# A change to a kernel

A Trainium2 kernel in raw Bass. Each change is traced through the code before it is run; then its result is given, and at the end why.

## The inputs

From the reference program:

~~~python
kernel_name = 'mk_gnn_ffn_d1_gnn_r32_29fac0'
~~~

The reference program's inputs, by name, type and shape:

~~~text
x: float32 [3125, 256]
src: int32 [50000]
dst: int32 [50000]
edge_weight: float32 [50000]
L0_gnn_W: float32 [256, 256]
L0_gnn_b: float32 [256]
L0_ffn_sW1: float32 [256, 256]
L0_ffn_sb1: float32 [256]
L0_ffn_sW2: float32 [256, 128]
L0_ffn_sb2: float32 [128]
L0_ffn_sW3: float32 [128, 256]
L0_ffn_sb3: float32 [256]
L0_ffn_eW1: float32 [4, 256, 128]
L0_ffn_eb1: float32 [4, 128]
L0_ffn_eW2: float32 [4, 128, 64]
L0_ffn_eb2: float32 [4, 64]
L0_ffn_eW3: float32 [4, 64, 256]
L0_ffn_eb3: float32 [4, 256]
L0_ffn_gW: float32 [256, 4]
L0_ffn_gb: float32 [4]
~~~

## The kernel

This version passes the check below. Parts that the changes do not touch are left out, as marked.

~~~python
from contextlib import ExitStack
import concourse.bass as bass
from concourse import mybir
P = 128
F32 = mybir.dt.float32
BF16 = mybir.dt.bfloat16
I32 = mybir.dt.int32
ALU = mybir.AluOpType
ACT = mybir.ActivationFunctionType
AX_X = mybir.AxisListType.X
LN_EPS = 1e-5
N_NODES, N_EDGES, D = 3125, 50000, 256
KD = D // P
N_TILES = -(-N_NODES // P)
TAIL = N_NODES - (N_TILES - 1) * P
PAIR = 2 * P
N_PAIRS = N_NODES // PAIR
N_CHUNKS = -(-N_EDGES // P)
TAIL_EDGES = N_EDGES - (N_CHUNKS - 1) * P
STEP = 8
BATCH = 8
PER_PAIR = PAIR // STEP
BATCHES = PER_PAIR // BATCH
COLS = -(-N_CHUNKS // BATCH) * BATCH
MARGIN = 32
WINDOW = STEP + 2 * MARGIN
LAST_CHUNKS = N_CHUNKS - N_PAIRS * PER_PAIR
E = 4
H1 = 6
GEN = 4
assert N_EDGES == N_NODES * P // STEP and LAST_CHUNKS <= BATCH and COLS % GEN == 0
def build(nc, x, src, src_tail, dst, dst_tail, wgt, wgt_tail, gnn_wt, gnn_b, sw1, ew1, b1,
          sw2, ew2, b2, sw3, ew3, b3, gate_w, gate_b, out, force_general=False):
    table = nc.dram_tensor("normalised_rows", [N_NODES, D], F32)
    with ExitStack() as ctx:
        def sb(name, shape, dt=F32):
            return ctx.enter_context(nc.sbuf_tensor(name, shape, dt))
        def bank(name):
            return ctx.enter_context(nc.psum_tensor(name, [P, 512], F32))
        def sem(name):
            return ctx.enter_context(nc.semaphore(name))
        x_sb = sb("x_sb", [P, N_TILES, D])
        xn_all = sb("xn_all", [P, N_TILES, D])
        stats0 = sb("stats0", [P, N_TILES, 6])
        mv0 = sb("mv0", [P, N_TILES, 2])
        std0 = sb("std0", [P, N_TILES])
        rstd0 = sb("rstd0", [P, N_TILES])
        shift0 = sb("shift0", [P, N_TILES])
        eps = sb("eps", [P, 1])
        src_all = sb("src_all", [P, COLS], I32)
        dst_i = sb("dst_i", [P, COLS], I32)
        dst_f = sb("dst_f", [P, COLS])
        rel_all = sb("rel_all", [P, COLS])
        w_all = sb("w_all", [P, COLS])
# ... lines 55 to 59 left out
        src_now = sb("src_now", [P, 2, PER_PAIR], I32)
        rel_now = sb("rel_now", [P, 2, PER_PAIR])
        w_now = sb("w_now", [P, 2, PER_PAIR])
        rows = sb("rows", [P, PER_PAIR, D])
# ... lines 64 to 66 left out
        before = sb("before", [P, E, E])
# ... lines 68 to 70 left out
        gnn_wt_sb = sb("gnn_wt_sb", [P, KD, D])
        gnn_b_sb = sb("gnn_b_sb", [P, D])
        sw1_sb = sb("sw1_sb", [P, KD, D])
        ew1_sb = sb("ew1_sb", [P, KD, E, P])
        b1_sb = sb("b1_sb", [P, H1])
        sw2_sb = sb("sw2_sb", [P, KD, P])
        ew2_sb = sb("ew2_sb", [P, E, P])
        b2_sb = sb("b2_sb", [P, 3])
        sw3_sb = sb("sw3_sb", [P, D])
        ew3_sb = sb("ew3_sb", [P, 2, D])
        b3_sb = sb("b3_sb", [E + 1, D])
        gate_w_sb = sb("gate_w_sb", [P, KD, E])
        gate_b_sb = sb("gate_b_sb", [P, E])
        agg_sb = sb("agg_sb", [P, KD, PAIR])
        x1 = sb("x1", [P, 2, D])
        stats = sb("stats", [P, 2, 6])
        mv = sb("mv", [P, 2, 2])
        std = sb("std", [P, 2])
        rstd = sb("rstd", [P, 2])
        xn = sb("xn", [P, 2, D])
        xt = sb("xt", [P, KD, PAIR])
# ... lines 92 to 107 left out
        mix = sb("mix", [P, 2, E + 1])
        mix_t = sb("mix_t", [E + 1, PAIR])
        h1 = sb("h1", [P, H1, PAIR])
        h2 = sb("h2", [P, 3, PAIR])
# ... lines 112 to 116 left out
        hid_ps = [bank(f"hid{k}_ps") for k in range(3)]
# ... lines 118 to 121 left out
        def by_half(t):
            return t[:, :].rearrange("p (k n) -> p k n", k=2)
        LG = 0
        MT = P
        s_x = [sem(f"s_x{g}") for g in range(7)]
        s_edges = sem("s_edges")
        s_w = sem("s_w")
        s_pad = sem("s_pad")
        s_const = sem("s_const")
        s_pre = sem("s_pre")
        s_edge = sem("s_edge")
        s_resid = sem("s_resid")
        s_std0 = sem("s_std0")
        s_normed_v = sem("s_normed_v")
        s_normed_a = sem("s_normed_a")
        s_table = sem("s_table")
        s_away = sem("s_away")
        s_away_t = sem("s_away_t")
        s_flag = sem("s_flag")
        s_staged = sem("s_staged")
        s_rows = [sem(f"s_rows{j}") for j in range(PER_PAIR)]
        s_select = [sem(f"s_select{b}") for b in range(BATCHES)]
        s_used = [sem(f"s_used{b}") for b in range(BATCHES)]
        s_summed = sem("s_summed")
        s_agg = sem("s_agg")
        steps_of_pair = (
            "lin x1 stats var std rstd xn turned xt logits h1a h1b l2 h2 mix mix_turned spread mixt mixed end y "
            "logit top low ex total inv gate gtop ahead tied tied_before glow gex order rank kept "
            "ktotal kinv").split()
        s = {n: sem("ffn_" + n) for n in steps_of_pair}
        s_l1 = [sem(f"s_l1_{k}") for k in range(3)]
# ... lines 153 to 160 left out
        groups = [(4 * g, 4) for g in range(6)] + [(N_TILES - 1, 1)]
        N_LOADS = 16
        block = ctx.enter_context(nc.Block())
        def tile_shape(tiles):
            return (2, P, PAIR) if tiles == 2 else (1, TAIL, TAIL)
        @block.sync
        def _(sp):
            for g, (t0, n) in enumerate(groups):
                if n == 4:
                    sp.dma_start(x_sb[:, t0:t0 + n, :],
                                 x[t0 * P:(t0 + n) * P, :].rearrange("(t p) d -> p t d", p=P)
                                 ).then_inc(s_x[g], 16)
                else:
                    sp.dma_start(x_sb[0:TAIL, t0, :], x[t0 * P:N_NODES, :]).then_inc(s_x[g], 16)
            for g, (t0, n) in enumerate(groups):
                sp.wait_ge(s_normed_v, g + 1)
                sp.wait_ge(s_normed_a, min(g + 1, 6))
                if n == 4:
                    sp.dma_start(table[t0 * P:(t0 + n) * P, :].rearrange("(t p) d -> p t d", p=P),
                                 xn_all[:, t0:t0 + n, :]).then_inc(s_table, 16)
                else:
                    sp.dma_start(table[t0 * P:N_NODES, :], xn_all[0:TAIL, t0, :]).then_inc(s_table, 16)
            def store(q, tiles):
                sp.wait_ge(s["y"], q + 1)
                if tiles == 2:
                    sp.dma_start(out[bass.ds(q * PAIR, PAIR), :].rearrange("(t p) d -> p t d", p=P),
                                 y[:, :, :]).then_inc(s_out, 16)
                else:
                    sp.dma_start(out[N_PAIRS * PAIR:N_NODES, :], y[0:TAIL, 0, :]).then_inc(s_out, 16)
            with sp.Fori(0, N_PAIRS) as q:
                store(q, 2)
            store(N_PAIRS, 1)
            sp.wait_ge(s_out, 16 * (N_PAIRS + 1))
        @block.gpsimd
        def _(pool):
# ... lines 196 to 212 left out
            pool.affine_select(out=owner[:, :, :], in_=owner[:, :, :], compare_op=ALU.is_ge,
                               fill=0.0, base=63, pattern=[[-P, 2], [-1, P]],
                               channel_multiplier=64).then_inc(s_const, 1)
            pool.wait_ge(s_table, 16 * len(groups))
            pool.wait_ge(s_flag, 1)
            def gather_pair(i, parity, chunks=PER_PAIR):
                pool.wait_ge(s_staged, i + 1)
                pool.sem_inc(s_held["pool"], 1)
                for j in range(chunks):
                    if j % BATCH == 0 and not (isinstance(i, int) and i == 0):
                        pool.wait_ge(s_used[j // BATCH], i)
                        pool.sem_inc(s_held["pool"], 1)
                    pool.indirect_dma_start(
                        rows[:, j, :], None, table[:, :],
                        bass.IndirectOffsetOnAxis(ap=src_now[:, parity, j:j + 1], axis=0)
                    ).then_inc(s_rows[j], 16)
            with pool.If(pool.value_load(flag[0:1, 0:1], min_val=0, max_val=1)):
                with pool.Fori(0, COLS // GEN) as g:
                    pool.wait_ge(s_gen_idx, g + 1)
                    pool.sem_inc(s_held["pool"], 1)
                    for j in range(GEN):
                        pool.indirect_dma_start(
                            rows[:, j, :], None, table[:, :],
                            bass.IndirectOffsetOnAxis(ap=src_now[:, 0, j:j + 1], axis=0)
                        ).then_inc(s_gen_rows[j], 16)
            with pool.Else():
                gather_pair(0, 0)
                gather_pair(1, 1)
                with pool.Fori(2, N_PAIRS, 2) as i:
                    gather_pair(i, 0)
                    gather_pair(i + 1, 1)
                gather_pair(N_PAIRS, 0, LAST_CHUNKS)
        @block.scalar
        def _(act):
            def load(dst_ap, src_ap, signal=s_w):
                act.dma_start(dst_ap, src_ap).then_inc(signal, 16)
            act.wait_ge(s_pad, 3)
            for whole, tail, to in ((dst, dst_tail, dst_i), (src, src_tail, src_all),
                                    (wgt, wgt_tail, w_all)):
                load(to[:, 0:N_CHUNKS - 1], whole, s_edges)
                load(to[0:TAIL_EDGES, N_CHUNKS - 1:N_CHUNKS], tail, s_edges)
            act.wait_ge(s_pad, 6)
            load(gnn_b_sb[:, :], gnn_b.to_broadcast([P, D]))
            load(gnn_wt_sb[:, :, :], gnn_wt.rearrange("(k p) n -> p k n", p=P))
            load(gate_w_sb[:, :, :], gate_w.rearrange("(k p) n -> p k n", p=P))
            load(gate_b_sb[:, :], gate_b.to_broadcast([P, E]))
            load(sw1_sb[:, :, :], sw1.rearrange("(k p) n -> p k n", p=P))
            load(ew1_sb[:, :, :, :], ew1)
            for e in range(E):
                half = 64 * (e % 2)
                load(ew2_sb[:, e, half:half + 64], ew2[e])
            load(b1_sb[:, :], b1)
            load(sw2_sb[:, :, :], sw2.rearrange("(k p) n -> p k n", p=P))
            load(b2_sb[:, :], b2)
            load(sw3_sb[:, :], sw3)
            load(ew3_sb[:, :, :], ew3)
            load(b3_sb[:, :], b3)
            for g, (t0, n) in enumerate(groups):
                r = P if n == 4 else TAIL
                act.wait_ge(s_pre, 4 * g + 2)
                act.activation(std0[0:r, t0:t0 + n], mv0[0:r, t0:t0 + n, 1], ACT.Sqrt,
                               bias=eps[0:r, :]).then_inc(s_std0, 1)
                if n == 4:
                    act.wait_ge(s_pre, 4 * g + 4)
                    for t in (t0 + 1, t0 + 3):
                        last = act.activation(xn_all[:, t, :], x_sb[:, t, :], ACT.Identity,
                                              bias=shift0[:, t:t + 1], scale=rstd0[:, t:t + 1])
                    last.then_inc(s_normed_a, 1)
            def copy_sums(q, parity, tok=PAIR):
                act.wait_ge(s_summed, q + 1)
                if not (isinstance(q, int) and q == 0):
                    act.wait_ge(s["lin"], q)
                act.activation(agg_sb[:, :, 0:tok], by_half(agg_ps[parity])[:, :, 0:tok],
                               ACT.Copy).then_inc(s_agg, 1)
            def ffn(q, tiles):
# ... lines 288 to 299 left out
                act.activation(ex[0:r, 0:T, :], low[0:r, 0:T, :], ACT.Exp).then_inc(s["ex"], 1)
                if not first:
                    act.wait_ge(s["l2"], q)
                for k in range(2):
                    act.wait_ge(s_l1[k], n)
                    for m in (2 * k, 2 * k + 1):
                        last = act.activation(h1[:, m, 0:tok], by_half(hid_ps[k])[:, m % 2, 0:tok],
                                              ACT.Relu, bias=b1_sb[:, m:m + 1])
                last.then_inc(s["h1a"], 1)
                act.wait_ge(s["glow"], n)
                act.activation(gex[0:r, 0:T, :], glow[0:r, 0:T, :], ACT.Exp).then_inc(s["gex"], 1)
                act.wait_ge(s["l2"], n)
# ... lines 312 to 322 left out
                    ffn(q, 2)
                ffn(N_PAIRS, 1)
            with act.Else():
                copy_sums(0, 0)
                ffn(0, 2)
                with act.Fori(1, N_PAIRS - 1, 2) as q:
                    copy_sums(q, 1)
# ... lines 330 to 337 left out
        def _(pe):
            pe.wait_ge(s_const, 9)
            pe.wait_ge(s_away, 1)
            pe.transpose(mid_ps[0:1, 0:P], away_max[:, :], ident[:, :]).then_inc(s_away_t, 1)
            pe.wait_ge(s_flag, 1)
            pe.wait_ge(s_w, 16 * N_LOADS)
            pe.wait_ge(s_pad, 8)
            def clear(parity):
                return pe.matmul(agg_ps[parity][:, :], zero_l[:, :], zero_r[:, :], start=True,
                                 stop=False, skip_group_check=True)
# ... lines 348 to 361 left out
            def ffn(q, tiles):
# ... lines 363 to 391 left out
                    last.then_inc(s["logits"], 1)
                def layer1(b):
                    if not first:
                        pe.wait_ge(s["h2"] if b < 2 else s["h1b"], q)
                    for m in (2 * b, 2 * b + 1):
                        for k in range(KD):
                            w = sw1_sb[:, k, m * P:(m + 1) * P] if m < 2 else ew1_sb[:, k, m - 2, :]
                            last = pe.matmul(by_half(hid_ps[b])[:, m % 2, 0:tok], w, xt[:, k, 0:tok],
                                             start=(k == 0), stop=(k == KD - 1))
                    last.then_inc(s_l1[b], 1)
                def layer2():
                    pe.wait_ge(s["h1a"], n)
                    pe.wait_ge(s["h1b"], n)
                    for k in range(KD):
                        pe.matmul(shared2_ps[:, 0:tok], sw2_sb[:, k, :], h1[:, k, 0:tok],
                                  start=(k == 0), stop=(k == KD - 1))
# ... lines 408 to 431 left out
                            pe.matmul(o, h2[:, 1 + k, c], ew3_sb[:, k, :], start=False, stop=False)
                        last = pe.matmul(o, mix_t[:, c], b3_sb[:, :], start=False, stop=True)
                    last.then_inc(s["end"], 1)
                return {5: [linear], 10: [turn], 13: [logits, lambda: layer1(0)],
                        14: [lambda: layer1(1)], 15: [lambda: layer1(2)], 18: [layer2],
                        20: [turn_gates], 22: [spread], 26: [layer3]}
            def run(steps):
                for at in sorted(steps):
                    for step in steps[at]:
                        step()
            def pair(i, parity, chunks=PER_PAIR):
                first = isinstance(i, int) and i == 0
                steps = {} if first else ffn(i - 1, 2)
                for j in range(chunks):
                    if j % BATCH == 0:
                        pe.wait_ge(s_select[j // BATCH], i + 1)
                    pe.wait_ge(s_rows[j], 16 * (i + 1))
                    last = add_chunk(j, parity, not first, chunks == PER_PAIR)
                    if STEP * j == MARGIN - STEP and not first:
                        last.then_inc(s_summed, 1)
                    elif j % BATCH == BATCH - 1:
                        last.then_inc(s_used[j // BATCH], 1)
                    if j == chunks - 1 and chunks < PER_PAIR:
                        last.then_inc(s_summed, 1)
                    if j == 26:
                        if not first:
                            pe.wait_ge(s_agg, i)
                        clear(1 - parity)
                    for step in steps.pop(j, []):
                        step()
                run(steps)
# ... lines 463 to 489 left out
                run(ffn(N_PAIRS, 1))
        @block.vector
        def _(dve):
            dve.memset(dst_i[:, N_CHUNKS - 1:COLS], N_NODES - 1).then_inc(s_pad, 1)
            dve.memset(src_all[:, N_CHUNKS - 1:COLS], 0).then_inc(s_pad, 1)
            dve.memset(w_all[:, N_CHUNKS - 1:COLS], 0.0).then_inc(s_pad, 1)
            dve.memset(ew2_sb[:, :, :], 0.0).then_inc(s_pad, 1)
            dve.memset(zero_l[:, :], 0.0).then_inc(s_pad, 1)
# ... lines 498 to 500 left out
            def stage(i, parity, n=PER_PAIR):
                if not (isinstance(i, int) and i < 2):
                    dve.wait_ge(s_used[BATCHES - 1], i - 1)
                c = bass.ds(i * PER_PAIR, n)
                dve.tensor_copy(src_now[:, parity, 0:n], src_all[:, c])
                dve.tensor_copy(rel_now[:, parity, 0:n], rel_all[:, c])
                dve.tensor_copy(w_now[:, parity, 0:n], w_all[:, c]).then_inc(s_staged, 1)
            def selectors(i, b, parity):
                if b == 0:
                    dve.wait_ge(s_staged, i + 1)
                if not (isinstance(i, int) and i == 0):
                    dve.wait_ge(s_used[b], i)
                for j in range(b * BATCH, (b + 1) * BATCH):
                    last = dve.tensor_scalar(select[:, j, :], iota[:, 0:WINDOW],
                                             rel_now[:, parity, j:j + 1], w_now[:, parity, j:j + 1],
                                             ALU.is_equal, ALU.mult)
                last.then_inc(s_select[b], 1)
            for g, (t0, n) in enumerate(groups):
                r = P if n == 4 else TAIL
                if g == 0:
                    dve.wait_ge(s_pad, 8)
                dve.wait_ge(s_x[g], 16)
                for t in range(t0, t0 + n):
                    last = dve.bn_stats(stats0[0:r, t, :], x_sb[0:r, t, :])
                last.then_inc(s_pre, 1)
                dve.wait_ge(s_pre, 4 * g + 1)
                for t in range(t0, t0 + n):
                    last = dve.bn_aggr(mv0[0:r, t, :], stats0[0:r, t, :])
                last.then_inc(s_pre, 1)
                dve.wait_ge(s_std0, g + 1)
                dve.reciprocal(rstd0[0:r, t0:t0 + n], std0[0:r, t0:t0 + n]).then_inc(s_pre, 1)
                dve.wait_ge(s_pre, 4 * g + 3)
                dve.scalar_tensor_tensor(out=shift0[0:r, t0:t0 + n], in0=mv0[0:r, t0:t0 + n, 0],
                                         scalar=-1.0, in1=rstd0[0:r, t0:t0 + n],
                                         op0=ALU.mult, op1=ALU.mult).then_inc(s_pre, 1)
                dve.wait_ge(s_pre, 4 * g + 4)
                for t in range(t0, t0 + n, 2):
                    last = dve.tensor_scalar(xn_all[0:r, t, :], x_sb[0:r, t, :], mv0[0:r, t, 0:1],
                                             rstd0[0:r, t:t + 1], ALU.subtract, ALU.mult)
                last.then_inc(s_normed_v, 1)
            dve.wait_ge(s_edges, 16 * 6)
            dve.wait_ge(s_const, 9)
            dve.tensor_copy(dst_f[:, :], dst_i[:, :]).then_inc(s_edge, 1)
            dve.wait_ge(s_edge, 1)
            dve.tensor_tensor(rel_all[:, :], dst_f[:, :], starts[:, :], ALU.subtract).then_inc(s_edge, 1)
            dve.wait_ge(s_edge, 2)
# ... lines 547 to 553 left out
            dve.wait_ge(s_away, 2)
            dve.tensor_scalar(flag[:, :], farthest[:, :], -1.0 if force_general else WINDOW / 2, None,
                              ALU.is_gt).then_inc(s_flag, 1)
            dve.wait_ge(s_w, 16 * N_LOADS)
            dve.wait_ge(s_normed_a, 6)
            dve.tensor_tensor(x_sb[:, 0:N_TILES - 1, :], x_sb[:, 0:N_TILES - 1, :],
                              gnn_b_sb[:, :].unsqueeze(1).to_broadcast([P, N_TILES - 1, D]), ALU.add)
            dve.tensor_tensor(x_sb[0:TAIL, N_TILES - 1, :], x_sb[0:TAIL, N_TILES - 1, :],
                              gnn_b_sb[0:TAIL, :], ALU.add).then_inc(s_resid, 1)
            dve.wait_ge(s_resid, 1)
            dve.wait_ge(s_flag, 1)
            def ffn(q, tiles):
                T, r, tok = tile_shape(tiles)
                first = isinstance(q, int) and q == 0
                n = q + 1
                flat = "p t d -> p (t d)"
                def residual():
                    dve.wait_ge(s["lin"], n)
                    if not first:
                        dve.wait_ge(s["y"], q)
                    dve.tensor_tensor(x1[0:r, 0:T, :], by_half(tok_ps)[0:r, 0:T, :],
# ... lines 575 to 593 left out
                def route():
                    R = slice(0, r), slice(0, T)
                    each = [r, T, E]
                    two = [r, T, E, E]
                    def wide(v):
                        return v[R].unsqueeze(2).to_broadcast(each)
# ... lines 600 to 638 left out
                        dve.wait_ge(s["mix_turned"], q)
                    dve.tensor_tensor(mix[0:r, 0:T, 0:E], kept[R], wide(kinv),
                                      ALU.mult).then_inc(s["mix"], 1)
                def relu1():
                    if not first:
                        dve.wait_ge(s["l2"], q)
                    dve.wait_ge(s_l1[2], n)
                    for m in (4, 5):
                        last = dve.tensor_scalar(h1[:, m, 0:tok], by_half(hid_ps[2])[:, m % 2, 0:tok],
                                                 b1_sb[:, m:m + 1], 0.0, ALU.add, ALU.max)
                    last.then_inc(s["h1b"], 1)
                def weigh():
                    dve.wait_ge(s["mix_turned"], n)
                    if not first:
                        dve.wait_ge(s["end"], q)
                    dve.tensor_copy(mix_t[:, 0:tok], mid_ps[0:E + 1, MT:MT + tok]).then_inc(s["mixt"], 1)
                    dve.wait_ge(s["h2"], n)
                    dve.wait_ge(s["spread"], n)
                    dve.tensor_tensor(h2[:, 1:3, 0:tok], h2[:, 1:3, 0:tok],
                                      by_half(gate_ps)[:, :, 0:tok], ALU.mult).then_inc(s["mixed"], 1)
                def finish():
                    dve.wait_ge(s["end"], n)
                    if not first:
                        dve.wait_ge(s_out, 16 * q)
                    dve.tensor_tensor(y[0:r, 0:T, :], by_half(tok_ps)[0:r, 0:T, :], x1[0:r, 0:T, :],
                                      ALU.add).then_inc(s["y"], 1)
                return residual, (lambda: (route(), relu1())), weigh, finish
            def pair(i, parity, next_n=PER_PAIR):
                first = isinstance(i, int) and i == 0
                steps = () if first else ffn(i - 1, 2)
                stage(i + 1, 1 - parity, next_n)
                for b in range(BATCHES):
                    if b < BATCHES - 1:
                        selectors(i, b + 1, parity)
                    else:
                        selectors(i + 1, 0, 1 - parity)
                    if not first:
                        steps[b]()
            def fetch_sums(q, n=PAIR):
                if not (isinstance(q, int) and q == 0):
                    dve.wait_ge(s["lin"], q)
                dve.tensor_copy(agg_sb[:, :, 0:n],
                                agg_all[:, :, bass.ds(q * PAIR, n)]).then_inc(s_agg, 1)
            with dve.If(dve.value_load(flag[0:1, 0:1], min_val=0, max_val=1)):
                dve.memset(agg_all[:, :, :], 0.0).then_inc(s_gen_add, 1)
# ... lines 684 to 705 left out
                                          ALU.add).then_inc(s_gen_add, 1)
                dve.wait_ge(s_gen_add, (COLS // GEN) * N_TILES + 1)
                fetch_sums(0)
                for step in ffn(0, 2):
                    step()
                with dve.Fori(1, N_PAIRS) as q:
                    fetch_sums(q)
                    for step in ffn(q, 2):
                        step()
                fetch_sums(N_PAIRS, TAIL)
                for step in ffn(N_PAIRS, 1):
                    step()
            with dve.Else():
                stage(0, 0)
                selectors(0, 0, 0)
                pair(0, 0)
                pair(1, 1)
                with dve.Fori(2, N_PAIRS - 2, 2) as i:
                    pair(i, 0)
                    pair(i + 1, 1)
                pair(N_PAIRS - 2, 0)
                pair(N_PAIRS - 1, 1, BATCH)
                for step in ffn(N_PAIRS - 1, 2):
                    step()
                for step in ffn(N_PAIRS, 1):
                    step()
def kernel(x, src, dst, edge_weight, L0_gnn_W, L0_gnn_b, L0_ffn_sW1, L0_ffn_sb1, L0_ffn_sW2,
           L0_ffn_sb2, L0_ffn_sW3, L0_ffn_sb3, L0_ffn_eW1, L0_ffn_eb1, L0_ffn_eW2, L0_ffn_eb2,
           L0_ffn_eW3, L0_ffn_eb3, L0_ffn_gW, L0_ffn_gb):
# ... lines 735 to 737 left out
    def chunks(a):
        a = np.asarray(a)
        whole = (N_CHUNKS - 1) * P
        return a[:whole].reshape(N_CHUNKS - 1, P).T, a[whole:].reshape(TAIL_EDGES, 1)
    def row(a):
        return np.asarray(a).reshape(1, -1)
    ew1 = np.asarray(L0_ffn_eW1).reshape(E, KD, P, P).transpose(2, 1, 0, 3)
    ew3 = np.asarray(L0_ffn_eW3).reshape(2, P, D).transpose(1, 0, 2)
    b1 = np.concatenate([np.asarray(L0_ffn_sb1).reshape(2, P), np.asarray(L0_ffn_eb1)]).T
    b2 = np.concatenate([row(L0_ffn_sb2), np.asarray(L0_ffn_eb2).reshape(2, P)]).T
    b3 = np.concatenate([np.asarray(L0_ffn_eb3), row(L0_ffn_sb3)])
    laid = [x, *chunks(src), *chunks(dst), *chunks(edge_weight), np.asarray(L0_gnn_W).T, row(L0_gnn_b),
            L0_ffn_sW1, ew1, b1, L0_ffn_sW2, L0_ffn_eW2, b2, L0_ffn_sW3, ew3, b3, L0_ffn_gW,
            row(L0_ffn_gb)]
    names = ["x", "src", "src_tail", "dst", "dst_tail", "wgt", "wgt_tail", "gnn_wt", "gnn_b", "sw1",
             "ew1", "b1", "sw2", "ew2", "b2", "sw3", "ew3", "b3", "gate_w", "gate_b"]
    nc = bacc.Bacc("TRN2", target_bir_lowering=False, num_devices=1)
    arrays, args = {}, []
    for name, a in zip(names, laid):
        a = np.ascontiguousarray(a)
        arrays[f"in_{name}"] = a
        args.append(nc.dram_tensor(f"in_{name}", a.shape, mybir.dt.from_np(a.dtype),
                                   kind="ExternalInput").ap())
    out = nc.dram_tensor("out", (N_NODES, D), F32, kind="ExternalOutput").ap()
# ... lines 762 to 764 left out
~~~

## The check

Each version is built for the chip and then run in the instruction-level simulator with its race detector on. The run must end, and the outputs must be finite and agree with the reference within bounds. A version can fail by a data race, a semaphore race, a deadlock, NaN or inf, wrong values, a read of memory that it has not written, or a refusal by the build. The simulator fills memory that was never written with NaN and refuses most reads of bytes that still belong to an earlier tile. The race detector takes semaphore waits and drains, with what follows from them, as order. Queue order serves between TensorE's matmuls and transposes, except in the row-tile case below; on another engine it does not order a compute instruction's write after an earlier compute instruction's read, whatever the distance. It also counts as data races, when nothing orders them, two engines on one PSUM bank and 32-partition quadrant, reads included; two matmuls from different row tiles of one tiling mode into one bank and quadrant; and two Pool instructions in which different Q7 cores both read or both write the same 16 partitions, the cores being counted from each operand's start partition. A wait on an engine's compute instruction covers its earlier compute instructions. Most reads of SBUF or PSUM bytes last written under another tensor's name are refused, padding included.

## Change 1, to the kernel above

~~~diff
--- before.py
+++ after.py
@@ -29,7 +29,7 @@
 H1 = 6
 GEN = 4
 assert N_EDGES == N_NODES * P // STEP and LAST_CHUNKS <= BATCH and COLS % GEN == 0
-def build(nc, x, src, src_tail, dst, dst_tail, wgt, wgt_tail, gnn_wt, gnn_b, sw1, ew1, b1,
+def build(nc, x, ends, ends_tail, wgt, wgt_tail, gnn_wt, gnn_b, sw1, ew1, b1,
           sw2, ew2, b2, sw3, ew3, b3, gate_w, gate_b, out, force_general=False):
     table = nc.dram_tensor("normalised_rows", [N_NODES, D], F32)
     with ExitStack() as ctx:
@@ -45,10 +45,15 @@
         mv0 = sb("mv0", [P, N_TILES, 2])
         std0 = sb("std0", [P, N_TILES])
         rstd0 = sb("rstd0", [P, N_TILES])
+        row_stats = sb("row_stats", [P, PER_PAIR, 6])
+        row_mv = sb("row_mv", [P, PER_PAIR, 2])
+        row_std = sb("row_std", [P, PER_PAIR])
+        row_rstd = sb("row_rstd", [P, PER_PAIR])
+        row_shift = sb("row_shift", [P, PER_PAIR])
         shift0 = sb("shift0", [P, N_TILES])
         eps = sb("eps", [P, 1])
-        src_all = sb("src_all", [P, COLS], I32)
-        dst_i = sb("dst_i", [P, COLS], I32)
+        ends_all = sb("ends_all", [P, 2, COLS], I32)
+        src_all, dst_i = ends_all[:, 0, :], ends_all[:, 1, :]
         dst_f = sb("dst_f", [P, COLS])
         rel_all = sb("rel_all", [P, COLS])
         w_all = sb("w_all", [P, COLS])
@@ -128,12 +133,20 @@
         s_w = sem("s_w")
         s_pad = sem("s_pad")
         s_const = sem("s_const")
-        s_pre = sem("s_pre")
+        s_stats0 = sem("s_stats0")
+        s_var0 = sem("s_var0")
+        s_std0 = sem("s_std0")
+        s_rstd0 = sem("s_rstd0")
+        s_shift0 = sem("s_shift0")
+        s_normed = sem("s_normed")
+        s_row_stats = sem("s_row_stats")
+        s_row_var = sem("s_row_var")
+        s_row_std = sem("s_row_std")
+        s_row_rstd = sem("s_row_rstd")
+        s_row_shift = sem("s_row_shift")
+        s_row_normed = sem("s_row_normed")
         s_edge = sem("s_edge")
         s_resid = sem("s_resid")
-        s_std0 = sem("s_std0")
-        s_normed_v = sem("s_normed_v")
-        s_normed_a = sem("s_normed_a")
         s_table = sem("s_table")
         s_away = sem("s_away")
         s_away_t = sem("s_away_t")
@@ -145,7 +158,7 @@
         s_summed = sem("s_summed")
         s_agg = sem("s_agg")
         steps_of_pair = (
-            "lin x1 stats var std rstd xn turned xt logits h1a h1b l2 h2 mix mix_turned spread mixt mixed end y "
+            "lin x1 stats var std rstd xn turned xt logits h1 l2 h2 mix mix_turned spread mixt mixed end y "
             "logit top low ex total inv gate gtop ahead tied tied_before glow gex order rank kept "
             "ktotal kinv").split()
         s = {n: sem("ffn_" + n) for n in steps_of_pair}
@@ -173,13 +186,30 @@
                 else:
                     sp.dma_start(x_sb[0:TAIL, t0, :], x[t0 * P:N_NODES, :]).then_inc(s_x[g], 16)
             for g, (t0, n) in enumerate(groups):
-                sp.wait_ge(s_normed_v, g + 1)
-                sp.wait_ge(s_normed_a, min(g + 1, 6))
+                sp.wait_ge(s_normed, g + 1)
                 if n == 4:
                     sp.dma_start(table[t0 * P:(t0 + n) * P, :].rearrange("(t p) d -> p t d", p=P),
                                  xn_all[:, t0:t0 + n, :]).then_inc(s_table, 16)
                 else:
                     sp.dma_start(table[t0 * P:N_NODES, :], xn_all[0:TAIL, t0, :]).then_inc(s_table, 16)
+            def load(dst_ap, src_ap):
+                sp.dma_start(dst_ap, src_ap).then_inc(s_w, 16)
+            sp.wait_ge(s_pad, 6)
+            load(gnn_b_sb[:, :], gnn_b.to_broadcast([P, D]))
+            load(gnn_wt_sb[:, :, :], gnn_wt.rearrange("(k p) n -> p k n", p=P))
+            load(gate_w_sb[:, :, :], gate_w.rearrange("(k p) n -> p k n", p=P))
+            load(gate_b_sb[:, :], gate_b.to_broadcast([P, E]))
+            load(sw1_sb[:, :, :], sw1.rearrange("(k p) n -> p k n", p=P))
+            load(ew1_sb[:, :, :, :], ew1)
+            for e in range(E):
+                half = 64 * (e % 2)
+                load(ew2_sb[:, e, half:half + 64], ew2[e])
+            load(b1_sb[:, :], b1)
+            load(sw2_sb[:, :, :], sw2.rearrange("(k p) n -> p k n", p=P))
+            load(b2_sb[:, :], b2)
+            load(sw3_sb[:, :], sw3)
+            load(ew3_sb[:, :, :], ew3)
+            load(b3_sb[:, :], b3)
             def store(q, tiles):
                 sp.wait_ge(s["y"], q + 1)
                 if tiles == 2:
@@ -213,13 +243,19 @@
             pool.affine_select(out=owner[:, :, :], in_=owner[:, :, :], compare_op=ALU.is_ge,
                                fill=0.0, base=63, pattern=[[-P, 2], [-1, P]],
                                channel_multiplier=64).then_inc(s_const, 1)
+            pool.wait_ge(s_edges, 16 * 4)
+            for j in range(PER_PAIR):
+                pool.indirect_dma_start(
+                    rows[:, j, :], None, x[:, :],
+                    bass.IndirectOffsetOnAxis(ap=src_all[:, j:j + 1], axis=0)
+                ).then_inc(s_rows[j], 16)
             pool.wait_ge(s_table, 16 * len(groups))
             pool.wait_ge(s_flag, 1)
             def gather_pair(i, parity, chunks=PER_PAIR):
                 pool.wait_ge(s_staged, i + 1)
                 pool.sem_inc(s_held["pool"], 1)
                 for j in range(chunks):
-                    if j % BATCH == 0 and not (isinstance(i, int) and i == 0):
+                    if j % BATCH == 0:
                         pool.wait_ge(s_used[j // BATCH], i)
                         pool.sem_inc(s_held["pool"], 1)
                     pool.indirect_dma_start(
@@ -227,6 +263,8 @@
                         bass.IndirectOffsetOnAxis(ap=src_now[:, parity, j:j + 1], axis=0)
                     ).then_inc(s_rows[j], 16)
             with pool.If(pool.value_load(flag[0:1, 0:1], min_val=0, max_val=1)):
+                for j in range(GEN):
+                    pool.wait_ge(s_rows[j], 16)
                 with pool.Fori(0, COLS // GEN) as g:
                     pool.wait_ge(s_gen_idx, g + 1)
                     pool.sem_inc(s_held["pool"], 1)
@@ -236,7 +274,6 @@
                             bass.IndirectOffsetOnAxis(ap=src_now[:, 0, j:j + 1], axis=0)
                         ).then_inc(s_gen_rows[j], 16)
             with pool.Else():
-                gather_pair(0, 0)
                 gather_pair(1, 1)
                 with pool.Fori(2, N_PAIRS, 2) as i:
                     gather_pair(i, 0)
@@ -244,40 +281,33 @@
                 gather_pair(N_PAIRS, 0, LAST_CHUNKS)
         @block.scalar
         def _(act):
-            def load(dst_ap, src_ap, signal=s_w):
-                act.dma_start(dst_ap, src_ap).then_inc(signal, 16)
-            act.wait_ge(s_pad, 3)
-            for whole, tail, to in ((dst, dst_tail, dst_i), (src, src_tail, src_all),
-                                    (wgt, wgt_tail, w_all)):
-                load(to[:, 0:N_CHUNKS - 1], whole, s_edges)
-                load(to[0:TAIL_EDGES, N_CHUNKS - 1:N_CHUNKS], tail, s_edges)
-            act.wait_ge(s_pad, 6)
-            load(gnn_b_sb[:, :], gnn_b.to_broadcast([P, D]))
-            load(gnn_wt_sb[:, :, :], gnn_wt.rearrange("(k p) n -> p k n", p=P))
-            load(gate_w_sb[:, :, :], gate_w.rearrange("(k p) n -> p k n", p=P))
-            load(gate_b_sb[:, :], gate_b.to_broadcast([P, E]))
-            load(sw1_sb[:, :, :], sw1.rearrange("(k p) n -> p k n", p=P))
-            load(ew1_sb[:, :, :, :], ew1)
-            for e in range(E):
-                half = 64 * (e % 2)
-                load(ew2_sb[:, e, half:half + 64], ew2[e])
-            load(b1_sb[:, :], b1)
-            load(sw2_sb[:, :, :], sw2.rearrange("(k p) n -> p k n", p=P))
-            load(b2_sb[:, :], b2)
-            load(sw3_sb[:, :], sw3)
-            load(ew3_sb[:, :, :], ew3)
-            load(b3_sb[:, :], b3)
+            act.wait_ge(s_pad, 2)
+            act.dma_start(ends_all[:, :, 0:N_CHUNKS - 1], ends).then_inc(s_edges, 16)
+            act.dma_start(ends_all[0:TAIL_EDGES, :, N_CHUNKS - 1:N_CHUNKS],
+                          ends_tail).then_inc(s_edges, 16)
+            act.dma_start(w_all[:, 0:N_CHUNKS - 1], wgt).then_inc(s_edges, 16)
+            act.dma_start(w_all[0:TAIL_EDGES, N_CHUNKS - 1:N_CHUNKS], wgt_tail).then_inc(s_edges, 16)
+            act.wait_ge(s_pad, 7)
             for g, (t0, n) in enumerate(groups):
                 r = P if n == 4 else TAIL
-                act.wait_ge(s_pre, 4 * g + 2)
+                act.wait_ge(s_var0, g + 1)
                 act.activation(std0[0:r, t0:t0 + n], mv0[0:r, t0:t0 + n, 1], ACT.Sqrt,
                                bias=eps[0:r, :]).then_inc(s_std0, 1)
-                if n == 4:
-                    act.wait_ge(s_pre, 4 * g + 4)
-                    for t in (t0 + 1, t0 + 3):
-                        last = act.activation(xn_all[:, t, :], x_sb[:, t, :], ACT.Identity,
-                                              bias=shift0[:, t:t + 1], scale=rstd0[:, t:t + 1])
-                    last.then_inc(s_normed_a, 1)
+                act.wait_ge(s_shift0, g + 1)
+                for t in range(t0, t0 + n):
+                    last = act.activation(xn_all[0:r, t, :], x_sb[0:r, t, :], ACT.Identity,
+                                          bias=shift0[0:r, t:t + 1], scale=rstd0[0:r, t:t + 1])
+                last.then_inc(s_normed, 1)
+            def normalise_rows(b):
+                c = slice(b * BATCH, (b + 1) * BATCH)
+                act.wait_ge(s_row_var, b + 1)
+                act.activation(row_std[:, c], row_mv[:, c, 1], ACT.Sqrt,
+                               bias=eps[:, :]).then_inc(s_row_std, 1)
+                act.wait_ge(s_row_shift, b + 1)
+                for j in range(b * BATCH, (b + 1) * BATCH):
+                    last = act.activation(rows[:, j, :], rows[:, j, :], ACT.Identity,
+                                          bias=row_shift[:, j:j + 1], scale=row_rstd[:, j:j + 1])
+                last.then_inc(s_row_normed, 1)
             def copy_sums(q, parity, tok=PAIR):
                 act.wait_ge(s_summed, q + 1)
                 if not (isinstance(q, int) and q == 0):
@@ -300,12 +330,12 @@
                 act.activation(ex[0:r, 0:T, :], low[0:r, 0:T, :], ACT.Exp).then_inc(s["ex"], 1)
                 if not first:
                     act.wait_ge(s["l2"], q)
-                for k in range(2):
+                for k in range(3):
                     act.wait_ge(s_l1[k], n)
                     for m in (2 * k, 2 * k + 1):
                         last = act.activation(h1[:, m, 0:tok], by_half(hid_ps[k])[:, m % 2, 0:tok],
                                               ACT.Relu, bias=b1_sb[:, m:m + 1])
-                last.then_inc(s["h1a"], 1)
+                last.then_inc(s["h1"], 1)
                 act.wait_ge(s["glow"], n)
                 act.activation(gex[0:r, 0:T, :], glow[0:r, 0:T, :], ACT.Exp).then_inc(s["gex"], 1)
                 act.wait_ge(s["l2"], n)
@@ -323,6 +353,8 @@
                     ffn(q, 2)
                 ffn(N_PAIRS, 1)
             with act.Else():
+                for b in range(BATCHES):
+                    normalise_rows(b)
                 copy_sums(0, 0)
                 ffn(0, 2)
                 with act.Fori(1, N_PAIRS - 1, 2) as q:
@@ -341,7 +373,7 @@
             pe.transpose(mid_ps[0:1, 0:P], away_max[:, :], ident[:, :]).then_inc(s_away_t, 1)
             pe.wait_ge(s_flag, 1)
             pe.wait_ge(s_w, 16 * N_LOADS)
-            pe.wait_ge(s_pad, 8)
+            pe.wait_ge(s_pad, 7)
             def clear(parity):
                 return pe.matmul(agg_ps[parity][:, :], zero_l[:, :], zero_r[:, :], start=True,
                                  stop=False, skip_group_check=True)
@@ -392,7 +424,7 @@
                     last.then_inc(s["logits"], 1)
                 def layer1(b):
                     if not first:
-                        pe.wait_ge(s["h2"] if b < 2 else s["h1b"], q)
+                        pe.wait_ge(s["h2"] if b < 2 else s["h1"], q)
                     for m in (2 * b, 2 * b + 1):
                         for k in range(KD):
                             w = sw1_sb[:, k, m * P:(m + 1) * P] if m < 2 else ew1_sb[:, k, m - 2, :]
@@ -400,8 +432,7 @@
                                              start=(k == 0), stop=(k == KD - 1))
                     last.then_inc(s_l1[b], 1)
                 def layer2():
-                    pe.wait_ge(s["h1a"], n)
-                    pe.wait_ge(s["h1b"], n)
+                    pe.wait_ge(s["h1"], n)
                     for k in range(KD):
                         pe.matmul(shared2_ps[:, 0:tok], sw2_sb[:, k, :], h1[:, k, 0:tok],
                                   start=(k == 0), stop=(k == KD - 1))
@@ -432,9 +463,9 @@
                             pe.matmul(o, h2[:, 1 + k, c], ew3_sb[:, k, :], start=False, stop=False)
                         last = pe.matmul(o, mix_t[:, c], b3_sb[:, :], start=False, stop=True)
                     last.then_inc(s["end"], 1)
-                return {5: [linear], 10: [turn], 13: [logits, lambda: layer1(0)],
-                        14: [lambda: layer1(1)], 15: [lambda: layer1(2)], 18: [layer2],
-                        20: [turn_gates], 22: [spread], 26: [layer3]}
+                return {6: [linear], 15: [turn], 17: [logits, lambda: layer1(0)],
+                        18: [lambda: layer1(1)], 19: [lambda: layer1(2)], 21: [layer2],
+                        25: [turn_gates], 27: [spread], 30: [layer3]}
             def run(steps):
                 for at in sorted(steps):
                     for step in steps[at]:
@@ -445,7 +476,10 @@
                 for j in range(chunks):
                     if j % BATCH == 0:
                         pe.wait_ge(s_select[j // BATCH], i + 1)
-                    pe.wait_ge(s_rows[j], 16 * (i + 1))
+                    if not first:
+                        pe.wait_ge(s_rows[j], 16 * (i + 1))
+                    elif j % BATCH == 0:
+                        pe.wait_ge(s_row_normed, j // BATCH + 1)
                     last = add_chunk(j, parity, not first, chunks == PER_PAIR)
                     if STEP * j == MARGIN - STEP and not first:
                         last.then_inc(s_summed, 1)
@@ -490,8 +524,7 @@
                 run(ffn(N_PAIRS, 1))
         @block.vector
         def _(dve):
-            dve.memset(dst_i[:, N_CHUNKS - 1:COLS], N_NODES - 1).then_inc(s_pad, 1)
-            dve.memset(src_all[:, N_CHUNKS - 1:COLS], 0).then_inc(s_pad, 1)
+            dve.memset(ends_all[:, :, N_CHUNKS - 1:COLS], N_NODES - 1).then_inc(s_pad, 1)
             dve.memset(w_all[:, N_CHUNKS - 1:COLS], 0.0).then_inc(s_pad, 1)
             dve.memset(ew2_sb[:, :, :], 0.0).then_inc(s_pad, 1)
             dve.memset(zero_l[:, :], 0.0).then_inc(s_pad, 1)
@@ -515,30 +548,7 @@
                                              rel_now[:, parity, j:j + 1], w_now[:, parity, j:j + 1],
                                              ALU.is_equal, ALU.mult)
                 last.then_inc(s_select[b], 1)
-            for g, (t0, n) in enumerate(groups):
-                r = P if n == 4 else TAIL
-                if g == 0:
-                    dve.wait_ge(s_pad, 8)
-                dve.wait_ge(s_x[g], 16)
-                for t in range(t0, t0 + n):
-                    last = dve.bn_stats(stats0[0:r, t, :], x_sb[0:r, t, :])
-                last.then_inc(s_pre, 1)
-                dve.wait_ge(s_pre, 4 * g + 1)
-                for t in range(t0, t0 + n):
-                    last = dve.bn_aggr(mv0[0:r, t, :], stats0[0:r, t, :])
-                last.then_inc(s_pre, 1)
-                dve.wait_ge(s_std0, g + 1)
-                dve.reciprocal(rstd0[0:r, t0:t0 + n], std0[0:r, t0:t0 + n]).then_inc(s_pre, 1)
-                dve.wait_ge(s_pre, 4 * g + 3)
-                dve.scalar_tensor_tensor(out=shift0[0:r, t0:t0 + n], in0=mv0[0:r, t0:t0 + n, 0],
-                                         scalar=-1.0, in1=rstd0[0:r, t0:t0 + n],
-                                         op0=ALU.mult, op1=ALU.mult).then_inc(s_pre, 1)
-                dve.wait_ge(s_pre, 4 * g + 4)
-                for t in range(t0, t0 + n, 2):
-                    last = dve.tensor_scalar(xn_all[0:r, t, :], x_sb[0:r, t, :], mv0[0:r, t, 0:1],
-                                             rstd0[0:r, t:t + 1], ALU.subtract, ALU.mult)
-                last.then_inc(s_normed_v, 1)
-            dve.wait_ge(s_edges, 16 * 6)
+            dve.wait_ge(s_edges, 16 * 4)
             dve.wait_ge(s_const, 9)
             dve.tensor_copy(dst_f[:, :], dst_i[:, :]).then_inc(s_edge, 1)
             dve.wait_ge(s_edge, 1)
@@ -554,20 +564,62 @@
             dve.wait_ge(s_away, 2)
             dve.tensor_scalar(flag[:, :], farthest[:, :], -1.0 if force_general else WINDOW / 2, None,
                               ALU.is_gt).then_inc(s_flag, 1)
+            def statistics(g):
+                t0, n = groups[g]
+                r = P if n == 4 else TAIL
+                dve.wait_ge(s_x[g], 16)
+                for t in range(t0, t0 + n):
+                    last = dve.bn_stats(stats0[0:r, t, :], x_sb[0:r, t, :])
+                last.then_inc(s_stats0, 1)
+                dve.wait_ge(s_stats0, g + 1)
+                for t in range(t0, t0 + n):
+                    last = dve.bn_aggr(mv0[0:r, t, :], stats0[0:r, t, :])
+                last.then_inc(s_var0, 1)
+            def reciprocals(g):
+                t0, n = groups[g]
+                r = P if n == 4 else TAIL
+                dve.wait_ge(s_std0, g + 1)
+                dve.reciprocal(rstd0[0:r, t0:t0 + n], std0[0:r, t0:t0 + n]).then_inc(s_rstd0, 1)
+                dve.wait_ge(s_rstd0, g + 1)
+                dve.scalar_tensor_tensor(out=shift0[0:r, t0:t0 + n], in0=mv0[0:r, t0:t0 + n, 0],
+                                         scalar=-1.0, in1=rstd0[0:r, t0:t0 + n],
+                                         op0=ALU.mult, op1=ALU.mult).then_inc(s_shift0, 1)
+            statistics(0)
+            for g in range(1, len(groups)):
+                statistics(g)
+                reciprocals(g - 1)
+            reciprocals(len(groups) - 1)
             dve.wait_ge(s_w, 16 * N_LOADS)
-            dve.wait_ge(s_normed_a, 6)
-            dve.tensor_tensor(x_sb[:, 0:N_TILES - 1, :], x_sb[:, 0:N_TILES - 1, :],
-                              gnn_b_sb[:, :].unsqueeze(1).to_broadcast([P, N_TILES - 1, D]), ALU.add)
-            dve.tensor_tensor(x_sb[0:TAIL, N_TILES - 1, :], x_sb[0:TAIL, N_TILES - 1, :],
-                              gnn_b_sb[0:TAIL, :], ALU.add).then_inc(s_resid, 1)
-            dve.wait_ge(s_resid, 1)
+            dve.wait_ge(s_normed, len(groups))
             dve.wait_ge(s_flag, 1)
+            def row_statistics(b):
+                c = slice(b * BATCH, (b + 1) * BATCH)
+                for j in range(b * BATCH, (b + 1) * BATCH):
+                    dve.wait_ge(s_rows[j], 16)
+                    last = dve.bn_stats(row_stats[:, j, :], rows[:, j, :])
+                last.then_inc(s_row_stats, 1)
+                dve.wait_ge(s_row_stats, b + 1)
+                for j in range(b * BATCH, (b + 1) * BATCH):
+                    last = dve.bn_aggr(row_mv[:, j, :], row_stats[:, j, :])
+                last.then_inc(s_row_var, 1)
+                dve.wait_ge(s_row_std, b + 1)
+                dve.reciprocal(row_rstd[:, c], row_std[:, c]).then_inc(s_row_rstd, 1)
+                dve.wait_ge(s_row_rstd, b + 1)
+                dve.scalar_tensor_tensor(out=row_shift[:, c], in0=row_mv[:, c, 0], scalar=-1.0,
+                                         in1=row_rstd[:, c], op0=ALU.mult,
+                                         op1=ALU.mult).then_inc(s_row_shift, 1)
+            def add_bias(q, tiles):
+                T, r, _ = tile_shape(tiles)
+                xq = x_sb[0:r, bass.ds(q * 2, T), :]
+                dve.tensor_tensor(xq, xq, gnn_b_sb[0:r, :].unsqueeze(1).to_broadcast([r, T, D]),
+                                  ALU.add).then_inc(s_resid, 1)
             def ffn(q, tiles):
                 T, r, tok = tile_shape(tiles)
                 first = isinstance(q, int) and q == 0
                 n = q + 1
                 flat = "p t d -> p (t d)"
                 def residual():
+                    dve.wait_ge(s_resid, n)
                     dve.wait_ge(s["lin"], n)
                     if not first:
                         dve.wait_ge(s["y"], q)
@@ -639,14 +691,6 @@
                         dve.wait_ge(s["mix_turned"], q)
                     dve.tensor_tensor(mix[0:r, 0:T, 0:E], kept[R], wide(kinv),
                                       ALU.mult).then_inc(s["mix"], 1)
-                def relu1():
-                    if not first:
-                        dve.wait_ge(s["l2"], q)
-                    dve.wait_ge(s_l1[2], n)
-                    for m in (4, 5):
-                        last = dve.tensor_scalar(h1[:, m, 0:tok], by_half(hid_ps[2])[:, m % 2, 0:tok],
-                                                 b1_sb[:, m:m + 1], 0.0, ALU.add, ALU.max)
-                    last.then_inc(s["h1b"], 1)
                 def weigh():
                     dve.wait_ge(s["mix_turned"], n)
                     if not first:
@@ -662,21 +706,29 @@
                         dve.wait_ge(s_out, 16 * q)
                     dve.tensor_tensor(y[0:r, 0:T, :], by_half(tok_ps)[0:r, 0:T, :], x1[0:r, 0:T, :],
                                       ALU.add).then_inc(s["y"], 1)
-                return residual, (lambda: (route(), relu1())), weigh, finish
+                return {0: [residual], 2: [route], 3: [weigh, finish]}
             def pair(i, parity, next_n=PER_PAIR):
                 first = isinstance(i, int) and i == 0
-                steps = () if first else ffn(i - 1, 2)
+                steps = {} if first else ffn(i - 1, 2)
                 stage(i + 1, 1 - parity, next_n)
+                add_bias(i, 2)
                 for b in range(BATCHES):
                     if b < BATCHES - 1:
                         selectors(i, b + 1, parity)
+                        if first:
+                            row_statistics(b + 1)
                     else:
                         selectors(i + 1, 0, 1 - parity)
-                    if not first:
-                        steps[b]()
+                    for step in steps.get(b, []):
+                        step()
+            def run(steps):
+                for b in sorted(steps):
+                    for step in steps[b]:
+                        step()
             def fetch_sums(q, n=PAIR):
                 if not (isinstance(q, int) and q == 0):
                     dve.wait_ge(s["lin"], q)
+                add_bias(q, 2 if n == PAIR else 1)
                 dve.tensor_copy(agg_sb[:, :, 0:n],
                                 agg_all[:, :, bass.ds(q * PAIR, n)]).then_inc(s_agg, 1)
             with dve.If(dve.value_load(flag[0:1, 0:1], min_val=0, max_val=1)):
@@ -706,18 +758,16 @@
                                           ALU.add).then_inc(s_gen_add, 1)
                 dve.wait_ge(s_gen_add, (COLS // GEN) * N_TILES + 1)
                 fetch_sums(0)
-                for step in ffn(0, 2):
-                    step()
+                run(ffn(0, 2))
                 with dve.Fori(1, N_PAIRS) as q:
                     fetch_sums(q)
-                    for step in ffn(q, 2):
-                        step()
+                    run(ffn(q, 2))
                 fetch_sums(N_PAIRS, TAIL)
-                for step in ffn(N_PAIRS, 1):
-                    step()
+                run(ffn(N_PAIRS, 1))
             with dve.Else():
                 stage(0, 0)
                 selectors(0, 0, 0)
+                row_statistics(0)
                 pair(0, 0)
                 pair(1, 1)
                 with dve.Fori(2, N_PAIRS - 2, 2) as i:
@@ -725,10 +775,9 @@
                     pair(i + 1, 1)
                 pair(N_PAIRS - 2, 0)
                 pair(N_PAIRS - 1, 1, BATCH)
-                for step in ffn(N_PAIRS - 1, 2):
-                    step()
-                for step in ffn(N_PAIRS, 1):
-                    step()
+                run(ffn(N_PAIRS - 1, 2))
+                add_bias(N_PAIRS, 1)
+                run(ffn(N_PAIRS, 1))
 def kernel(x, src, dst, edge_weight, L0_gnn_W, L0_gnn_b, L0_ffn_sW1, L0_ffn_sb1, L0_ffn_sW2,
            L0_ffn_sb2, L0_ffn_sW3, L0_ffn_sb3, L0_ffn_eW1, L0_ffn_eb1, L0_ffn_eW2, L0_ffn_eb2,
            L0_ffn_eW3, L0_ffn_eb3, L0_ffn_gW, L0_ffn_gb):
@@ -746,10 +795,11 @@
     b1 = np.concatenate([np.asarray(L0_ffn_sb1).reshape(2, P), np.asarray(L0_ffn_eb1)]).T
     b2 = np.concatenate([row(L0_ffn_sb2), np.asarray(L0_ffn_eb2).reshape(2, P)]).T
     b3 = np.concatenate([np.asarray(L0_ffn_eb3), row(L0_ffn_sb3)])
-    laid = [x, *chunks(src), *chunks(dst), *chunks(edge_weight), np.asarray(L0_gnn_W).T, row(L0_gnn_b),
+    ends = [np.stack(a, axis=1) for a in zip(chunks(src), chunks(dst))]
+    laid = [x, *ends, *chunks(edge_weight), np.asarray(L0_gnn_W).T, row(L0_gnn_b),
             L0_ffn_sW1, ew1, b1, L0_ffn_sW2, L0_ffn_eW2, b2, L0_ffn_sW3, ew3, b3, L0_ffn_gW,
             row(L0_ffn_gb)]
-    names = ["x", "src", "src_tail", "dst", "dst_tail", "wgt", "wgt_tail", "gnn_wt", "gnn_b", "sw1",
+    names = ["x", "ends", "ends_tail", "wgt", "wgt_tail", "gnn_wt", "gnn_b", "sw1",
              "ew1", "b1", "sw2", "ew2", "b2", "sw3", "ew3", "b3", "gate_w", "gate_b"]
     nc = bacc.Bacc("TRN2", target_bir_lowering=False, num_devices=1)
     arrays, args = {}, []
~~~

### Trace

1. Hunks, in order.
- `build` and `kernel`: `src`/`dst` are merged into `ends`, `ends_tail`.
- Buffers: `row_stats`, `row_mv`, `row_std`, `row_rstd`, `row_shift` are added. `ends_all` [128,2,392] replaces two tensors; `src_all`, `dst_i` become views.
- Semaphores: `s_pre`, `s_normed_v`, `s_normed_a` give way to per-stage ones plus six `s_row_*`; `h1a`/`h1b` become `h1`.
- sync: one `s_normed` wait per table store; 16 weight loads move here.
- gpsimd: 32 gathers from `x` precede the table wait; `gather_pair(0, 0)` goes; GEN waits on `s_rows` are added.
- scalar: four edge loads, all `xn_all` tiles, `normalise_rows`, third ReLU bank.
- tensor: `s_pad` 7, `h1` waits, step table moved, pair 0 waits on `s_row_normed`.
- vector: statistics after the flag, `row_statistics`, `add_bias` per pair, `relu1` removed, step slots moved.

2. Constants: N_TILES 25, TAIL 53, N_PAIRS 12, PER_PAIR 32, N_CHUNKS 391, COLS 392, TAIL_EDGES 80, LAST_CHUNKS 7, BATCHES 4. SBUF grows by 768+256+3·128 = 1408 bytes per partition, which is small; semaphores grow by about seven.

3. Are the `s_pad` counts reachable? Eight memsets (five printed, so three unprinted) became seven. `act.wait_ge(s_pad, 2)` covers `ends_all` and `w_all`; sync's 6 covers `ew2_sb`, now third; scalar and tensor ask for 7. Vector's own wait for 8 is gone. Its read of padded `dst_i` follows `s_edges` 64, whose DMAs follow `s_pad` 2. Its later writes over anything memset follow `dve.wait_ge(s_normed, len(groups))`, and scalar passed `s_pad` 7 before that. Ordered.

4. Edge shapes: stacking (128,390) pairs on axis 1 gives (128,2,390), matching `ends_all[:, :, 0:N_CHUNKS - 1]`; tails give (80,2,1), matching `ends_all[0:TAIL_EDGES, :, 390:391]`. Four DMAs make 64, the full count awaited by vector and gpsimd. Padded sources are now 3124 rather than 0, a valid row with weight 0. Writes and reads stay under the name `ends_all`.

5. Prologue: could the engines block one another? Vector waits `s_edges`, `s_const`, and `s_away` 2 through the tensor transpose, which waits only on `s_const` and `s_away`. Then statistics(0), statistics(1), reciprocals(0), and so on. Scalar group 0: `s_var0` 1, Sqrt, `s_shift0` 1, supplied by reciprocals(0), which waits on `s_std0` 1. The middle group g=3 repeats this with 4; the last, g=6, uses reciprocals(6) with 53 partitions. `s_normed` reaches 7. Sync then stores the table and issues loads: 6 + 4 + 6 = 16, so `s_w` is 256. Vector's `s_w` wait comes after reciprocals(6), so nothing circular forms.

6. Same-engine hazards in it: `bn_aggr` follows `s_stats0`; `shift0` follows `s_rstd0`, and its `mv0` read follows `s_std0`, which followed `s_var0`. Weights read by scalar in `ffn` follow tensor signals sent after tensor's `s_w` wait.

7. Pair 0 rows. The gather writes `rows[:, j, :]` from `x` and brings `s_rows[j]` to 16. Vector batch 0 waits 16 on j 0..7, takes `bn_stats`, waits `s_row_stats` 1, aggregates, increments `s_row_var`. Scalar writes `row_std`; vector waits `s_row_std`, takes the reciprocal, waits, writes `row_shift`; scalar waits `s_row_shift` 1 and normalises in place. The vector reads of `rows` precede that write through `s_row_stats`. Tensor waits `s_row_normed` 1 at j=0; the signal sits on the batch's last activation, which covers the eight. Batches 1, 2, 3 repeat with 2, 3, 4. Per-row normalisation commutes with the gather, so values agree.

8. Could the second gather overtake? `gather_pair(1, 1)` waits `s_used[b]` 1, sent by tensor after reading normalised batch b, hence after scalar and vector. It lifts `s_rows[j]` to 32, which pair 1 awaits; vector's earlier wait for 16 can be met only by the first gather. The Trainium skill's warning about two DMAs in flight sharing a semaphore (the DMA page) does not bite here, since each `s_rows[j]` has one DMA outstanding. In the general branch, the four reused slots are first waited to 16.

9. Is `s_held["pool"]` disturbed by losing pair 0's increment? Its waiters, if any, are unprinted; nothing printed waits on it.

10. `add_bias(i, 2)`: it writes tiles 2i, 2i+1 of `x_sb`. Earlier readers are scalar (`s_normed` 7) and `bn_stats` (`s_stats0`). Residual of q waits `s_resid` q+1: in pair 1, q=0 needs 1, given in pair 0; q=11 needs 12; `add_bias(N_PAIRS, 1)` gives 13 on tile 24, 53 rows. The general branch counts alike. Both SBUF inputs start at partition 0.

11. `h1`: scalar now writes m=0..5 after `l2` q, each bank after `s_l1[k]`. `layer2` waits `h1` n on the last activation, covering all six; `layer1(2)` waits `h1` q before rewriting `hid_ps[2]`. Bank aliases are unprinted, but tensor learns at `layer2`, as before, that bank 2 was read. Scalar's wait for `s_l1[2]` before `gex` needs no route result: those matmuls follow logits on tensor, so no cycle is visible.

12. Moved steps: does `linear` at 6 instead of 10 lose cover? At 10 it followed `s_select[1]`, sent by vector after the previous `finish`; at 6 it follows only `s_select[0]`, sent before `weigh` and `finish`. If `linear` lacked its own order against `finish` reading `tok_ps`, that would race. Its lines are left out. In the passing kernel, however, the last pair has seven chunks, so `linear` of ffn(11) already ran with only `s_select[0]` 13, and ffn(12) with no further selector wait. A version that passed the detector there holds that order inside shared code. Other steps move later, never earlier.

13. Deadlock in pair i=5. Tensor j=3 signals `s_summed` 5; scalar copies; `linear` at 6 gets `s_agg` 5. Vector issues selectors(5,1) before residual, so j=8..15 run and `turn` at 15 follows `xn`. Selectors(5,2) and (5,3) precede route; logits at 17 and layer1 to 19 need batch 2 only. Route feeds `turn_gates` at 25. Selectors(6,0) needs `s_used[0]` 6 from j=7, then `weigh` handshakes with 25 and 27 and `finish` with 30. Chunk 31 needs nothing newer. Stage(7) in pair 6 then needs `s_used[3]` 6. No cycle.

14. Last pair: chunks 0..6. j=3 makes `s_summed` 12, j=6 makes 13, then `linear` waits `s_agg` 12, available from j=3. The remaining steps run afterwards, and vector runs ffn(11), `add_bias`, ffn(12). Closed.

15. Weighing: no printed line yields a failure. The riskiest new access is scalar's in-place write of `rows`, closed by `act.wait_ge(s_row_shift, b + 1)` before it and `pe.wait_ge(s_row_normed, j // BATCH + 1)` after. Residual doubt lies in unprinted waits of `linear` and in bank aliases. The forecast is a pass.

Verdict before the run: it passes the check (chance of passing: 82 in 100).

### Result

The version was refused by the build.

~~~text
ValueError: Your last dimension for ends_all ap.ap=[[784, 80], [392, 2]] isn't contiguous! This results in O(n) DMAs for 1 element each. Fix or silence with `dma_start(..., allow_slow_non_contiguous=True)` or `with nc.allow_non_contiguous_dma(reason=...)`, which add [1, 1] padding
  line 812, in kernel: build(nc, *args, out)
  line 282, in build: @block.scalar
  line 286, in _: act.dma_start(ends_all[0:TAIL_EDGES, :, N_CHUNKS - 1:N_CHUNKS],
~~~

## Trying a fix

The build refuses the destination of the tail load at `ends_all[0:TAIL_EDGES, :, N_CHUNKS - 1:N_CHUNKS]`. A partition row holds 2 · 392 = 784 elements, hence `[784, 80]`; source and destination columns lie 392 apart, hence `[392, 2]`; the single column at 390 gives a size-1 dimension that the message no longer lists. The last listed dimension therefore steps by 392. Merging `src_all` and `dst_i` into `ends_all` brought this about. Before, each tail load wrote one column per partition. A repair must load each end separately and raise both `s_edges` waits from 64 to 80. It should also keep the DRAM side unstepped: slices of a (80, 2, 1) `ends_tail` would step by 2. Stacking the tails on axis 0 gives two contiguous (80, 1) blocks. The whole load ends in a run of 390 and stays merged.

~~~diff
--- before.py
+++ after.py
@@ -244,5 +244,5 @@
                                fill=0.0, base=63, pattern=[[-P, 2], [-1, P]],
                                channel_multiplier=64).then_inc(s_const, 1)
-            pool.wait_ge(s_edges, 16 * 4)
+            pool.wait_ge(s_edges, 16 * 5)
             for j in range(PER_PAIR):
                 pool.indirect_dma_start(
@@ -284,6 +284,7 @@
             act.wait_ge(s_pad, 2)
             act.dma_start(ends_all[:, :, 0:N_CHUNKS - 1], ends).then_inc(s_edges, 16)
-            act.dma_start(ends_all[0:TAIL_EDGES, :, N_CHUNKS - 1:N_CHUNKS],
-                          ends_tail).then_inc(s_edges, 16)
+            for k, to in enumerate((src_all, dst_i)):
+                act.dma_start(to[0:TAIL_EDGES, N_CHUNKS - 1:N_CHUNKS],
+                              ends_tail[k]).then_inc(s_edges, 16)
             act.dma_start(w_all[:, 0:N_CHUNKS - 1], wgt).then_inc(s_edges, 16)
             act.dma_start(w_all[0:TAIL_EDGES, N_CHUNKS - 1:N_CHUNKS], wgt_tail).then_inc(s_edges, 16)
@@ -549,5 +550,5 @@
                                              ALU.is_equal, ALU.mult)
                 last.then_inc(s_select[b], 1)
-            dve.wait_ge(s_edges, 16 * 4)
+            dve.wait_ge(s_edges, 16 * 5)
             dve.wait_ge(s_const, 9)
             dve.tensor_copy(dst_f[:, :], dst_i[:, :]).then_inc(s_edge, 1)
@@ -796,5 +797,5 @@
     b2 = np.concatenate([row(L0_ffn_sb2), np.asarray(L0_ffn_eb2).reshape(2, P)]).T
     b3 = np.concatenate([np.asarray(L0_ffn_eb3), row(L0_ffn_sb3)])
-    ends = [np.stack(a, axis=1) for a in zip(chunks(src), chunks(dst))]
+    ends = [np.stack(a, axis=k) for k, a in zip((1, 0), zip(chunks(src), chunks(dst)))]
     laid = [x, *ends, *chunks(edge_weight), np.asarray(L0_gnn_W).T, row(L0_gnn_b),
             L0_ffn_sW1, ew1, b1, L0_ffn_sW2, L0_ffn_eW2, b2, L0_ffn_sW3, ew3, b3, L0_ffn_gW,
~~~

Each tail load again has the form that passed before the change: 80 partitions, one column, from a contiguous block of 80 values. Five edge loads raise `s_edges` to 80, which both waits now ask for, so neither reads early nor hangs. No space is added. The refusal stopped the build at the scalar block, so a fault in the moved steps, the in-place normalisation or a left-out line may still show. A pass is the likelier result. Chance of passing: 80 in 100.

The patched version passed the check.

The pass confirms that the five edge loads build and that both waits for 80 are met; the patched version was not run on a chip. The patch cures the fault and gives up only the merged tail load. "A repair must load each end separately" is too strong: the refused side only has to be free of a stepped last dimension behind the partitions, and a layout with the two ends next to each other would give that too. No run tested the contiguous `ends_tail` blocks alone.

## Why change 1 failed

The rule is the builder's own, as its message puts it for this raw Bass kernel: unless the exception is asked for, the last dimension of a DMA's access pattern has to be contiguous, and a size-1 dimension behind it does not make it so. The partition dimension of the SBUF side is not held to this: each patched tail destination still steps by 784 from partition to partition with one element in each, and it builds. The Trainium skill's DMA page agrees that a strided last dimension lowers to one descriptor per element, and advises rearranging. In the passing kernel each end had its own tensor and its own tail load, so no second stepped dimension stood behind the partitions.

On a chip. The build refuses this version, so no program exists and nothing reaches a chip.

The trace in hindsight. Step 4 went wrong. It said "tails give (80,2,1), matching `ends_all[0:TAIL_EDGES, :, 390:391]`" and compared shapes only, taking equal shape as enough for a legal DMA operand. The strides were never written out. The bulk load in the same step is contiguous over 390 elements and went through unchanged.

Step 15 said "no printed line yields a failure" and placed the risk in the in-place write of `rows`; the printed tail DMA already decided the case.

Step 12 misread the step table. It asked about "`linear` at 6 instead of 10", but the diff moves `linear` from 5 to 6; 10 was the place of `turn`. Both 5 and 6 come after the wait on `s_select[0]` and before the one on `s_select[1]`, so the move took no selector wait away from `linear`. This slip did not cause the refusal.

The patched version leaves the in-place normalisation, the moved steps and the `h1` handshake as the change wrote them, and it passed. The forecast of step 15 therefore held for everything but the tail load and what had to follow it: the count of edge loads and the layout of `ends_tail`.

To carry over. When separate tensors are packed into one and a DMA takes a single-column slice, write out its [step, count] pairs with size-1 dimensions dropped. On the SBUF side, where a pair is left behind the partition dimension, check that the innermost one steps by 1, or that the exception is asked for on purpose. Matching shapes do not show it.
